# First hidden-layer group's products moved from the score banks to the four-bank ring, with matching waits and a 512-byte shift of the upper attention buffers

A Trainium2 kernel in raw Bass, reviewed for correctness before it was run.

## The reference

~~~python
import numpy as np
import jax
import jax.numpy as jnp
def _softmax(x, axis=-1):
    return jax.nn.softmax(x, axis=axis)
def _gelu(x):
    return jax.nn.gelu(x, approximate=True)
def _silu(x):
    return jax.nn.silu(x)
def _sigmoid(x):
    return jax.nn.sigmoid(x)
def _layernorm(x, axis=-1, eps=1e-05):
    m = jnp.mean(x, axis=axis, keepdims=True)
    v = jnp.var(x, axis=axis, keepdims=True)
    return (x - m) / jnp.sqrt(v + eps)
def _scatter_add(tgt, idx, src, axis=0):
    return tgt.at[idx].add(src)
def _segment_sum(src, seg, n):
    return jax.ops.segment_sum(src, seg, n)
kernel_name = 'mk_flamingo_gated_d1_seqx_r2_4c112f'
def setup_inputs(seed: int=0):
    np.random.seed(seed)
    _w = jnp.asarray
    def _rec_inputs():
        import jax
        import jax.numpy as jnp
        _rk = jax.random.key(seed)
        x = -0.0002928 + 1 * jax.random.normal(jax.random.fold_in(_rk, 1), (8, 224, 512), jnp.float32)
        _lenS = 224 - jax.random.randint(jax.random.fold_in(_rk, 7), (8,), 0, max(1, 224 // 4) + 1, jnp.int32)
        _lenS2 = 750 - jax.random.randint(jax.random.fold_in(_rk, 8), (8,), 0, max(1, 750 // 4) + 1, jnp.int32)
        _ctx_1024P = jax.random.normal(jax.random.fold_in(_rk, 11), (8, 16, 512), jnp.float32)
        _ctx_1024c = jax.random.dirichlet(jax.random.fold_in(_rk, 511), 0.3 * jnp.ones((16,), jnp.float32), (8, 750))
        _ctx_1024t = jnp.einsum('bsk,bkd->bsd', _ctx_1024c, _ctx_1024P)
        _ctx_1024t = _ctx_1024t * jax.lax.rsqrt(jnp.mean(jnp.square(_ctx_1024t)) + 1e-12) * 0.953939
        ctx_1024 = -1.39393e-06 + 0.999914 * (_ctx_1024t + 0.3 * jax.random.normal(jax.random.fold_in(_rk, 611), (8, 750, 512), jnp.float32))
        _g = jax.random.normal(jax.random.fold_in(_rk, 9001), (2, 1), jnp.float32)
        _g = jnp.sign(_g) * jnp.maximum(jnp.abs(_g), 1.0) + (_g == 0) * 1.0
        g_xattn = _g[0]
        g_ffn = _g[1]
        return (x, ctx_1024, g_xattn, g_ffn)
    x, ctx_1024, g_xattn, g_ffn = _rec_inputs()
    def _L0_xattn_setup():
        import jax, jax.numpy as jnp
        import numpy as np
        QUERY_DIM = 512
        CONTEXT_DIM = 512
        HEADS = 8
        DIM_HEAD = 64
        INNER = HEADS * DIM_HEAD
        SCALE = DIM_HEAD ** (-0.5)
        key = jax.random.key(seed)
        ks = jax.random.split(key, 7)
        B, N, M = (2, 1024, 1024)
        x = jax.random.normal(ks[0], (B, N, QUERY_DIM), dtype=jnp.float32)
        context = jax.random.normal(ks[1], (B, M, CONTEXT_DIM), dtype=jnp.float32)
        Wq = jax.random.normal(ks[2], (QUERY_DIM, INNER), dtype=jnp.float32) * QUERY_DIM ** (-0.5)
        Wk = jax.random.normal(ks[3], (CONTEXT_DIM, INNER), dtype=jnp.float32) * CONTEXT_DIM ** (-0.5)
        Wv = jax.random.normal(ks[4], (CONTEXT_DIM, INNER), dtype=jnp.float32) * CONTEXT_DIM ** (-0.5)
        Wo = jax.random.normal(ks[5], (INNER, QUERY_DIM), dtype=jnp.float32) * INNER ** (-0.5)
        bo = jax.random.normal(ks[6], (QUERY_DIM,), dtype=jnp.float32) * 0.01
        return {'x': x, 'context': context, 'Wq': Wq, 'Wk': Wk, 'Wv': Wv, 'Wo': Wo, 'bo': bo}
    _L0_xattn_all = _L0_xattn_setup()
    _L0_xattn_in = {k: v for k, v in _L0_xattn_all.items() if k in ('Wq', 'Wk', 'Wv', 'Wo', 'bo')}
    del _L0_xattn_all
    def _L0_ffn_setup():
        import jax, jax.numpy as jnp
        import numpy as np
        TEMPERATURE = 0.5
        CAPACITY_FACTOR = 1.25
        TOP_K = 1
        key = jax.random.key(seed)
        ks = jax.random.split(key, 5)
        B, S, D, H, E = (4, 1024, 512, 1024, 8)
        s = 0.02
        return {'x': jax.random.normal(ks[0], (B, S, D), jnp.float32), 'gate_w': jax.random.normal(ks[1], (E, D), jnp.float32) * s, 'gate_b': jnp.zeros((E,), jnp.float32), 'rms_w': jnp.ones((E,), jnp.float32), 'w1': jax.random.normal(ks[2], (E, D, H), jnp.float32) * s, 'b1': jnp.zeros((E, H), jnp.float32), 'w2': jax.random.normal(ks[3], (E, H, D), jnp.float32) * s, 'b2': jnp.zeros((E, D), jnp.float32)}
    _L0_ffn_all = _L0_ffn_setup()
    _L0_ffn_in = {k: v for k, v in _L0_ffn_all.items() if k in ('gate_w', 'gate_b', 'rms_w', 'w1', 'b1', 'w2', 'b2')}
    del _L0_ffn_all
    return {'x': x, 'ctx_1024': ctx_1024, 'g_xattn': g_xattn, 'g_ffn': g_ffn, 'L0_xattn_Wq': _L0_xattn_in['Wq'], 'L0_xattn_Wk': _L0_xattn_in['Wk'], 'L0_xattn_Wv': _L0_xattn_in['Wv'], 'L0_xattn_Wo': _L0_xattn_in['Wo'], 'L0_xattn_bo': _L0_xattn_in['bo'], 'L0_ffn_gate_w': _L0_ffn_in['gate_w'], 'L0_ffn_gate_b': _L0_ffn_in['gate_b'], 'L0_ffn_rms_w': _L0_ffn_in['rms_w'], 'L0_ffn_w1': _L0_ffn_in['w1'], 'L0_ffn_b1': _L0_ffn_in['b1'], 'L0_ffn_w2': _L0_ffn_in['w2'], 'L0_ffn_b2': _L0_ffn_in['b2']}
def reference(x, ctx_1024, g_xattn, g_ffn, L0_xattn_Wq, L0_xattn_Wk, L0_xattn_Wv, L0_xattn_Wo, L0_xattn_bo, L0_ffn_gate_w, L0_ffn_gate_b, L0_ffn_rms_w, L0_ffn_w1, L0_ffn_b1, L0_ffn_w2, L0_ffn_b2):
    import jax
    import jax.numpy as jnp
    def _L0_xattn_ref(x, context, Wq, Wk, Wv, Wo, bo):
        import jax, jax.numpy as jnp
        import numpy as np
        QUERY_DIM = 512
        CONTEXT_DIM = 512
        HEADS = 8
        DIM_HEAD = 64
        INNER = HEADS * DIM_HEAD
        SCALE = DIM_HEAD ** (-0.5)
        B, N, _ = x.shape
        M = context.shape[1]
        q = (x @ Wq).reshape(B, N, HEADS, DIM_HEAD)
        k = (context @ Wk).reshape(B, M, HEADS, DIM_HEAD)
        v = (context @ Wv).reshape(B, M, HEADS, DIM_HEAD)
        sim = jnp.einsum('bihd,bjhd->bhij', q.astype(jnp.float32), k.astype(jnp.float32)) * SCALE
        attn = jax.nn.softmax(sim, axis=-1).astype(v.dtype)
        out = jnp.einsum('bhij,bjhd->bihd', attn, v).reshape(B, N, INNER)
        return out @ Wo + bo
    def _L0_ffn_ref(x, gate_w, gate_b, rms_w, w1, b1, w2, b2):
        import jax, jax.numpy as jnp
        import numpy as np
        TEMPERATURE = 0.5
        CAPACITY_FACTOR = 1.25
        TOP_K = 1
        B, S, D = x.shape
        E = gate_w.shape[0]
        xf = x.reshape(-1, D)
        N = xf.shape[0]
        logits = xf @ gate_w.T + gate_b
        eps = jnp.finfo(logits.dtype).eps
        ms = jnp.mean(logits * logits, axis=-1, keepdims=True)
        logits = logits * jax.lax.rsqrt(ms + eps) * rms_w
        gates = jax.nn.softmax(logits / TEMPERATURE, axis=-1)
        g, idx = jax.lax.top_k(gates, TOP_K)
        g, idx = (g[:, 0], idx[:, 0])
        capacity = min(int(np.ceil(N * TOP_K / E * CAPACITY_FACTOR)), N)
        counts = jnp.zeros((E,), jnp.int32).at[idx].add(1)
        active = (counts > 0) & (capacity >= 1)
        mask = active[idx].astype(gates.dtype)
        masked = g * mask
        norm_g = masked / (masked + 1e-06)
        h = jax.nn.gelu(jnp.einsum('nd,edh->neh', xf, w1) + b1, approximate=False)
        y = jnp.einsum('neh,ehd->ned', h, w2) + b2
        out = (y * norm_g[:, None, None]).sum(axis=1)
        return out.reshape(B, S, D)
    x = x + jnp.tanh(g_xattn[0]) * _L0_xattn_ref(_layernorm(x, axis=-1), ctx_1024, L0_xattn_Wq, L0_xattn_Wk, L0_xattn_Wv, L0_xattn_Wo, L0_xattn_bo)
    x = x + jnp.tanh(g_ffn[0]) * _L0_ffn_ref(_layernorm(x, axis=-1), L0_ffn_gate_w, L0_ffn_gate_b, L0_ffn_rms_w, L0_ffn_w1, L0_ffn_b1, L0_ffn_w2, L0_ffn_b2)
    return x
_drawn_inputs = setup_inputs
def setup_inputs(seed=0):
    import zlib
    import numpy as np
    out = dict(_drawn_inputs(seed))
    spreads = {'L0_ffn_gate_b': (0.0, 0.8),
     'L0_ffn_rms_w': (1.0, 0.6),
     'L0_ffn_b1': (0.0, 0.1),
     'L0_ffn_b2': (0.0, 0.1)}
    factors = {'L0_xattn_bo': 8.0, 'L0_ffn_gate_w': 8.0}
    for name, (base, spread) in spreads.items():
        noise = np.random.default_rng([zlib.crc32(name.encode()), seed]).standard_normal(out[name].shape)
        drawn = base * np.exp(spread * noise) if base else spread * noise
        out[name] = jnp.asarray(drawn.astype(out[name].dtype))
    for name, factor in factors.items():
        out[name] = (out[name] * factor).astype(out[name].dtype)
    return out
~~~

## The kernel before

This version passed the check below.

Parts that the change does not touch are left out, as marked.

~~~python
from contextlib import ExitStack
import concourse.bass as bass
from concourse import mybir
ALU = mybir.AluOpType
ACT = mybir.ActivationFunctionType
F32 = mybir.dt.float32
F32R = mybir.dt.float32r
AX = mybir.AxisListType
P = 128
B, NQ, D = 8, 224, 512
NK = 750
H, DH = 8, 64
G = 4
KC = D // P
QT = NQ // 2
KT = NK // 6
NKT = NK // KT
SK = NK // 3
HALVES = [(0, 376), (376, NK)]
HK = 376
N = B * NQ
NE, HID = 8, 1024
HT = HID // P
TT = N // P
NP = 2
PT = TT // NP
NA = PT + 4
XB = 3
TH = PT * P // 2
JS = HT // 2
GATE_STEPS = 16
X_MIXED = ["P7", "P5", "P6", "P4"]
BLOCKS = [(0, 0), (1, 1), (1, 0), (0, 1)]
MIX = ["P1", "P6", "P2", "P7", "P5", "P4", "P3"]
W_OF = {"P1": 0, "P2": 1, "P4": 2, "P5": 3, "P6": 4, "P7": 5, "P3": 6}
BANK_OF = {"P1": 0, "P6": 1, "P2": 2, "P7": 1, "P5": 0, "P4": 2, "P3": 1}
SUMS = ["U2", "C11", "U3", "C22", "V", "C21", "C12"]
NS = len(SUMS)
NM = len(MIX)
TURNS = [(0, 0, 1), (1, 0, 0)]
RESULTS = {(1, 0, 0): {4: 0, 6: 1}, (1, 0, 1): {3: 2}, (1, 0, 2): {3: 3, 6: 4}, (1, 0, 3): {3: 5, 6: 6}}
POOL_LOWS = 4
LN_EPS = 1e-5
RMS_EPS = 1.1920928955078125e-07
TEMPERATURE = 0.5
NORM_EPS = 1e-6
def number(item, b):
    kind, db = item[0], item[1]
    n = b + db
    if kind == "B":
        return item[2] + 1
    if kind == "C":
        return n * KC + (item[2] * 2 + item[3] + 1)
    if kind in ("X", "O", "Y"):
        return n * 2 + (item[2] + 1)
    if kind == "K":
        return n * 8 + (item[2] * 4 + item[4] * 2 + item[3] + 1)
    if kind == "Q":
        return n * 4 + (item[2] * 2 + item[3] + 1)
    if kind == "V":
        return n * 12 + (item[2] * 6 + item[3] + 1)
    if kind == "T":
        return n * 24 + (item[2] * 3 + item[3] + 1)
    if kind in "SRM":
        return n * 16 + (item[2] * 2 + item[3] + 1)
    assert kind in "PD"
    return n * 8 + (item[2] + 1)
SCALER = ("act", "pool")
LATE_HEAD = 4
BANKED = "XKQVTOYPB"
RING = 4
Y_BANKS = (3, 0)
def plan(text):
    items = []
    for word in text.split():
        db = {"<": -1, ">": 1}.get(word[1:2], 0)
        items.append((word[0], db, *(int(n) for n in word[1 + abs(db):].split(".") if n)))
    return items
HEAD_PLAN = plan("""
    N0 C0.0 C0.1 L0.0 L0.1 A0.0 A0.1 K0.0.0 C1.0 N1 X0 C1.1 X1 N2 K0.1.0 K0.0.1 Q0.0 K0.1.1 S0.0 N3 N4 V0.0 Q0.1
    S0.1 S1.0 R0.0 N5 V0.1 N6 V0.2 M0.0 M0.1 V0.3 V0.4 R0.1 V0.5 N7 S1.1
""")
BODY_PLAN = plan("""
    D<7 R1.0 K1.0.0 T0.0 R1.1 Q1.0 K1.1.0 T0.1 T0.2 M1.0 S2.0 S2.1 O<0 D0 P0 M1.1 R2.0 L<1.0 A<1.0 T1.0 K1.0.1
    R2.1 O<1 T1.1 S3.0 S3.1 L<1.1 T1.2 K1.1.1 R3.0 Y<0 M2.0 A<1.1 V1.0 M2.1 V1.1 D1 P1 R3.1 T2.0 T2.1 T2.2 M3.0
    S4.0 S4.1 R4.0 P2 D2 M3.1 R4.1 V1.2 C>0.0 Y<1 V1.3 T3.0 L>0.0 T3.1 T3.2 C>0.1 Q1.1 M4.0 V1.4 M4.1 A>0.0 P3
    S5.0 S5.1 D3 L>0.1 V1.5 R5.0 V>0.0 T4.0 R5.1 M5.0 T4.1 T4.2 X>0 S6.0 S6.1 C>1.0 A>0.1 R6.0 V>0.1 V>0.2 K>0.0.0
    X>1 K>0.1.0 R6.1 P4 M5.1 D4 T5.0 T5.1 C>1.1 M6.0 T5.2 S7.0 M6.1 S7.1 D5 P5 K>0.0.1 R7.0 T6.0 R7.1 Q>0.0 V>0.3
    M7.0 T6.1 T6.2 S>0.0 S>0.1 M7.1 Q>0.1 K>0.1.1 V>0.4 R>0.0 P6 D6 T7.0 T7.1 M>0.0 T7.2 V>0.5 R>0.1 S>1.0 P7
    M>0.1 S>1.1
""")
END_PLAN = plan("""
    M1.0 R1.0 D<7 T0.0 K1.0.0 K1.1.0 T0.1 K1.0.1 T0.2 R1.1 Q1.0 S2.0 S2.1 R2.0 M1.1 O<0 P0 D0 L<1.0 T1.0 V1.0 R2.1
    M2.0 V1.1 T1.1 M2.1 T1.2 S3.0 S3.1 O<1 D1 A<1.0 P1 L<1.1 T2.0 A<1.1 Z R3.0 T2.1 Y<0 R3.1 M3.0 K1.1.1 V1.2 M3.1
    S4.0 T2.2 Q1.1 R4.0 S4.1 P2 F G0 D2 V1.3 V1.4 T3.0 Y<1 T3.1 G1 T3.2 M4.0 S5.0 G2 M4.1 S5.1 G3 R4.1 W0.0 P3 V1.5
    R5.0 R5.1 W0.1 D3 U0 T4.0 T4.1 T4.2 S6.0 R6.0 M5.0 S6.1 M5.1 B0 U1 W0.2 R6.1 P4 U2 W0.3 U3 T5.0 T5.1 M6.0 T5.2
    D4 S7.0 S7.1 P5 M6.1 R7.0 T6.0 D5 T6.1 T6.2 R7.1 M7.0 M7.1 U4 P6 U5 U6 W0.4 H0 T7.0 T7.1 D6 T7.2 H1 P7 D7 H2
    H3 H4 O0 O1 W1.0 W1.1 W1.2 H5 H6 L1.0 L1.1 W1.3 A1.0 A1.1 W1.4
""")
WEIGHT_PIECES = [("wk", 0), ("wq", 0), ("wv", 0), ("wk", 1), ("wq", 1), ("wv", 1), ("wo", 0), ("wo", 1)]
POOL_PIECES = (3, 4, 5, 6, 7)
GW = G * DH
def scaler(item, b):
    return "act" if isinstance(b, int) and b == B - 1 and item[2] >= LATE_HEAD else SCALER[item[3]]
def banks(plan, before):
    def in_turn(items):
        items = [i for i in items if i[0] in BANKED]
# ... lines 108 to 118 left out
def flamingo_kernel(nc, x, ctx, g_xattn, g_ffn, Wq, Wk, Wv, Wo, bo, gate_w, gate_b, rms_w, w1, b1, w2, b2, out,
                    x2_scratch, xt_scratch):
    FIRST, MIDDLE, LAST = [i for i in BODY_PLAN if i[1] >= 0], BODY_PLAN, END_PLAN
# ... lines 122 to 128 left out
    with ExitStack() as st:
        def sem(name):
            return st.enter_context(nc.semaphore(name))
        def alloc(stack, name, shape, dt=F32):
            return stack.enter_context(nc.sbuf_tensor(name, shape, dt))
# ... lines 134 to 137 left out
        w2_stage = alloc(st, "w2_stage", [P, 2, D])
        w2s = [alloc(st, "w2s0", [P, 2, 2, D], F32R), None]
        ps = [st.enter_context(nc.psum_tensor(f"bank{i}", [P, 512], F32)) for i in range(RING)]
        ps_scores = [st.enter_context(nc.psum_tensor(f"scores{i}", [P, 4, 256], F32)) for i in range(2)]
        with ExitStack() as att:
            def a(name, shape, dt=F32):
                return alloc(att, name, shape, dt)
            wk = a("wk", [P, 2, KC, D], F32R)
            wv = a("wv", [P, 2, KC, D], F32R)
            ctxT = a("ctxT", [P, 2, KC, NK], F32R)
            wq = a("wq", [P, 2, KC, D], F32R)
            kst, vst, qst = [None] * 2, [None] * 2, [None] * 2
            kst[0] = a("keys0", [P, G, NK], F32R)
            vst[0] = a("values0", [P, NKT, G // 2, 4, DH], F32R)
            qst[0] = a("queries0", [P, 2, G, NQ], F32R)
            ctx_raw = a("ctx_raw", [P, KC, HK])
            xnT = a("xnT", [P, 2, KC, NQ], F32R)
            with ExitStack() as staging:
                ctx_head = alloc(staging, "ctx_head", [P, KC, NK - HK])
            kst[1] = a("keys1", [P, G, NK], F32R)
            vst[1] = a("values1", [P, NKT, G // 2, 4, DH], F32R)
            qst[1] = a("queries1", [P, 2, G, NQ], F32R)
            wo = a("wo", [P, 2, KC, D], F32R)
            with ExitStack() as staging:
                w_raw = alloc(staging, "w_raw", [P, len(WEIGHT_PIECES), KC, GW])
            probs = a("probs", [P, 4, NK])
            probsT = a("probsT", [P, 2, 3, 2 * NQ], F32R)
            att_tmp = a("att_tmp", [P, NQ])
            att_sum = a("att_sum", [P, NQ])
            attT = a("attT", [P, 2, H // 2, NQ], F32R)
            xres = a("xres", [P, 2, D])
            yT = a("yT", [P, 2, KC, QT])
            xa = a("xa", [P, 2, D])
            stats = a("stats", [P, 4, 6])
            mean_var = a("mean_var", [P, 4, 2])
            rstd = a("rstd", [P, 4])
# ... lines 174 to 177 left out
        ffn = st
        x_raw = alloc(ffn, "x_raw", [P, KC, 2 * TH])
        xs = alloc(ffn, "xs", [P, NM, 2, 2, TH], F32R)
        h_full = alloc(ffn, "h_full", [P, 4, TH])
        b2_sum = alloc(ffn, "b2_sum", [P, D])
        x_mix = alloc(ffn, "x_mix", [P, 3, 2, TH])
        w1s = [alloc(ffn, "w1s0", [P, 2, NM, 2, P], F32R), None]
        w1_stage = alloc(ffn, "w1_stage", [P, 8, 2, P])
        h_sum = alloc(ffn, "h_sum", [P, 5, TH])
        hs = [alloc(ffn, "hs0", [P, 2, 2, 2 * TH], F32R), None]
        w1s[1] = alloc(ffn, "w1s1", [P, 2, NM, 2, P], F32R)
# ... lines 189 to 227 left out
        w1_loaded, w1_step, w1_split = sem("w1_loaded"), sem("w1_step"), sem("w1_split")
        w2_loaded, w2_hi, w2_split = sem("w2_loaded"), sem("w2_hi"), sem("w2_split")
        mix_psum, p1_out, sum_out = sem("mix_psum"), sem("p1_out"), sem("sum_out")
        h_hi, h_act, h_split = sem("h_hi"), sem("h_act"), sem("h_split")
        y_psum, y_added = sem("y_psum"), sem("y_added")
        gate_psum, gate_copied, gate_tr = sem("gate_psum"), sem("gate_copied"), sem("gate_tr")
        gate_step, gate_pow, gate_exp = sem("gate_step"), sem("gate_pow"), sem("gate_exp")
        gate_split = sem("gate_split")
        x2_loaded = [sem(f"x2_loaded{i}") for i in range(XB)]
        x2_last_loaded = sem("x2_last_loaded")
        out_ready = sem("out_ready")
        out_stored = [sem(f"out_stored{i}") for i in range(PT)]
        passed = {k: sem(f"{k}_waits_passed") for k in ("sp", "act", "dve", "pool")}
        block = st.enter_context(nc.Block())
        mb = [ps_scores[i // 2][:, 2 * (i % 2):2 * (i % 2) + 2, :].rearrange("p a n -> p (a n)") for i in range(4)]
        def x_source(i):
            name = MIX[i]
            if name in ("P7", "P6", "P4"):
                return x_mix[:, ("P7", "P6", "P4").index(name)]
            kc, half = {"P1": (0, 0), "P2": (2, 0), "P3": (2, 1), "P5": (0, 1)}[name]
            return x_raw[:, kc:kc + 2, half * TH:(half + 1) * TH]
        def upto(m, g, c):
            p, e, j = g
            return e * (JS * m) + (m * (p * NE * JS + j) + c)
        def at(g, there):
            return isinstance(g[1], int) and g == there
        def results_of(g):
            return RESULTS.get(g, {}) if isinstance(g[1], int) else {}
        def turns(g):
            return isinstance(g[1], int) and g in TURNS
        def early(g, back):
            p, e, j = g
            return isinstance(e, int) and (p * NE + e) * JS + j < back
        def previous(g):
            p, e, j = g
            if j == 0 and isinstance(e, int) and e == 0:
                return (p - 1, NE - 1, JS - 1) if p else None
            return p, e, j - 1
        def following(g):
# ... lines 267 to 269 left out
            if isinstance(e, int) and e == NE - 1:
                return (p + 1, 0, 0) if p + 1 < NP else None
            return p, e + 1, 0
        def steps(eng, run, begin=(0, 0, 0)):
# ... lines 274 to 288 left out
        def _(sp):
# ... lines 290 to 347 left out
            def load_x_raw(p):
                for half in range(2):
                    kc = slice(2 * half, 2 * half + 2)
                    sp.dma_start(x_raw[:, kc, :], xt_scratch.rearrange("p c b q -> p c (b q)")[
                        :, kc, 2 * TH * p:2 * TH * (p + 1)]).then_inc(x_raw_loaded, 16)
            def load_x2(k):
                if k >= XB:
# ... lines 355 to 361 left out
            def load_first():
                sp.wait_ge(in_psum["K"], number(("K", 0, 1, 1, 1), B - 1))
                for qt in range(2):
                    sp.wait_ge(yT_stored[qt], 16 * (B // NP))
                load_x_raw(0)
                sp.wait_ge(in_psum["S"], number(("S", 0, G - 1, 1), B - 1))
                load_w1((0, 0, 0))
                sp.dma_start(b1T[:, :], b1).then_inc(b1_loaded, 16)
            def batch(name, plan, b):
# ... lines 371 to 382 left out
                for qt in range(2):
# ... lines 384 to 387 left out
                    if name != "last":
                        if name != "first":
                            sp.wait_ge(in_psum["Y"], number(("Y", -1, qt), b))
                            alone(sp, passed["sp"])
                        sp.wait_ge(in_psum["X"], number(("X", 0, qt), b))
                        alone(sp, passed["sp"])
                        load_x(b + 1, qt)
                if name != "last":
                    load_ctx(b + 1, 1)
            batches(sp, batch)
            sp.wait_ge(in_psum["Q"], number(("Q", 0, 1, 1), B - 1))
            sp.dma_start(b2_rows, b2).then_inc(b2_loaded, 16)
            load_w1((0, 0, 1))
# ... lines 401 to 412 left out
            def step(g):
# ... lines 414 to 429 left out
                if at(g, (0, NE - 1, 2)):
                    sp.wait_ge(gate_tr, 1)
                    for k in range(XB):
                        load_x2(k)
                if at(g, (1, 0, 3)):
                    sp.wait_ge(x_split, NM + POOL_LOWS)
                    sp.wait_ge(x_split_pool, NM - POOL_LOWS)
# ... lines 437 to 444 left out
        def _(pe):
            def three(bank, parts, first=True, last=True):
                n, total = 0, 3 * len(parts)
                for s, m in parts:
                    for i, j in ((0, 0), (0, 1), (1, 0)):
                        mm = pe.matmul(bank, s[i], m[j], start=first and n == 0, stop=last and n == total - 1)
                        n += 1
                return mm
            def transposes(bank, tile, rows, cols):
                for c in range(KC):
                    t = pe.transpose(bank[:, c * rows:(c + 1) * rows], tile[0:rows, c * cols:(c + 1) * cols],
                                     ident[0:rows, 0:rows])
                return t
            def make(item, b, bank_table):
                kind = item[0]
                if kind in "RMDLAWGUZCNF":
                    return
                if kind == "H":
                    return product((0, 0, 0), item[2])
                n = number(item, b)
                if kind in BANKED:
                    i, before = bank_table[item]
                    bank = ps[i]
                    if before is not None:
                        pe.wait_ge(lo_out[before[0]], number(before, b))
                db = item[1]
                if kind == "X":
                    pe.wait_ge(ln_out, n_ln(0, b + db, item[2]))
                    last = transposes(bank, xa[:, item[2], :], QT, P)
                elif kind == "Y":
                    pe.wait_ge(ln_out, n_ln(1, b + db, item[2]))
                    last = transposes(bank, xa[:, item[2], :], QT, P)
                elif kind == "K":
                    _, _, g, p, half = item
                    k0, k1 = HALVES[half]
                    cols = slice((2 * g + p) * P, (2 * g + p + 1) * P)
                    keys = slice(k0, k1)
                    for c in range(KC):
                        pe.wait_ge(lo_out["C"], number(("C", db, half, c // 2), b))
                        last = three(bank[:, 0:k1 - k0], [([wk[:, s, c, cols] for s in range(2)],
                                                           [ctxT[:, s, c, keys] for s in range(2)])],
# ... lines 486 to 536 left out
                    qt = item[2]
                    pe.wait_ge(att_lo, (b + db + 1) * (H // 2))
                    rows = slice(qt * QT, (qt + 1) * QT)
                    last = three(bank[0:QT, :], [([attT[:, s, c, rows] for s in range(2)],
                                                  [wo[:, s, c, :] for s in range(2)]) for c in range(KC)])
                elif kind == "B":
                    pe.wait_ge(b2_loaded, 16)
                    pe.wait_ge(small_set, 1)
                    last = pe.matmul(bank[:, :], ones8, b2_rows, start=True, stop=True)
                last.then_inc(in_psum[kind], 1)
            def product(g, i):
                name = MIX[i]
                p, e, j = g
                if i == 0:
                    pe.wait_ge(w1_split, upto(2, g, 2))
                    if at(g, (0, 0, 0)):
                        pe.wait_ge(exp_out, 16 * B)
                if at(g, (p, 0, 0)):
                    if p and i >= POOL_LOWS:
                        pe.wait_ge(x_split_pool, i - POOL_LOWS + 1)
                    else:
                        pe.wait_ge(x_split, p * NM + i + 1)
                last_reader = {"P1": (-1, "V"), "P6": (-1, "C12"), "P2": (-1, "C21"),
                               "P7": (0, "U2"), "P4": (0, "C11"), "P3": (0, "U3")}.get(name)
                if last_reader and not (last_reader[0] and early(g, 1)):
                    pe.wait_ge(sum_out, upto(NS, g, NS * last_reader[0] + SUMS.index(last_reader[1]) + 1))
                if name == "P5":
                    pe.wait_ge(p1_out, upto(1, g, 1))
                n = 0
                for kc in range(2):
                    for s, m in ((0, 0), (0, 1), (1, 0)):
                        mm = pe.matmul(mb[BANK_OF[name]][:, 0:TH], w1s[j % 2][:, s, W_OF[name], kc, :],
                                       xs[:, i, m, kc, :], start=n == 0, stop=n == 5)
                        n += 1
                mm.then_inc(mix_psum, 1)
            def second(g, t):
                p, e, j = g
                if t == 0:
                    pe.wait_ge(w2_split, upto(1, g, 1))
                    pe.wait_ge(h_split, upto(4, g, 3))
                if t == 3:
                    pe.wait_ge(h_split, upto(4, g, 4))
                if early(g, 1) and t < RING:
                    if t == 0:
                        pe.wait_ge(lo_out["B"], 1)
                        pe.wait_ge(lo_out["P"], B * H)
                        pe.wait_ge(lo_out["O"], B * 2)
                else:
                    if at(g, (0, 0, 1)) and t < 2:
                        pe.wait_ge(lo_out["Y"], B * 2 - 1 + t)
                    pe.wait_ge(y_added, upto(NM, g, t - 3))
                bank = ps[(3 * j + t) % RING]
                n = 0
                for ht in range(2):
                    for s, m in ((0, 0), (0, 1), (1, 0)):
                        mm = pe.matmul(bank[:, :], hs[j % 2][:, s, ht, t * P:(t + 1) * P], w2s[j % 2][:, m, ht, :],
                                       start=n == 0, stop=n == 5)
                        n += 1
                mm.then_inc(y_psum, 1)
            def last_y(qt):
                pe.wait_ge(ln_out, n_ln(1, B - 1, qt))
                pe.wait_ge(y_added, qt + 4)
                transposes(ps[Y_BANKS[qt]], xa[:, qt, :], QT, P).then_inc(in_psum["Y"], 1)
            pe.wait_ge(consts_set, 3)
            def weights_split(n):
# ... lines 602 to 606 left out
            def early_items(plan):
                for item in plan:
                    if item[0] in "KQV" and item[1] == 0:
                        weights_split(WEIGHT_PIECES.index((f"w{item[0].lower()}", item[2])) + 1)
                    elif item[0] == "T":
                        weights_split(6)
# ... lines 613 to 624 left out
            def gate(p, part):
                if part < 2:
# ... lines 627 to 634 left out
                    for name, kc in terms:
                        for c in range(2):
                            for s in range(2):
                                mm = pe.matmul(mb[3][:, 0:TH], gate_st[:, kc + c, :], xs[:, MIX.index(name), s, c, :],
                                               start=n == 0, stop=n == 4 * len(terms) - 1)
                                n += 1
                    mm.then_inc(gate_psum, 1)
                else:
                    pe.wait_ge(gate_copied, 2 * p + 2)
# ... lines 644 to 667 left out
        def _(dve):
# ... lines 669 to 691 left out
            def drain(item, b, bank_table):
# ... lines 693 to 730 left out
                if kind == "B":
                    dve.wait_ge(in_psum["B"], 1)
                    dve.tensor_copy(b2_sum[:, :], ps[bank_table[item][0]][:, :]).then_inc(lo_out["B"], 1)
                    return
                bank = ps[bank_table[item][0]]
# ... lines 736 to 764 left out
            def special(item, b, bank_table):
                kind, db = item[0], item[1]
                if kind == "S":
                    _, _, h, qt = item[:4]
                    i = (h % 2) * 2 + qt
                    dve.wait_ge(in_psum["S"], number(item, b))
                    dve.tensor_reduce(neg_max[0:QT, i:i + 1], ps_scores[qt][0:QT, 0:3, 0:SK], AX.XY, ALU.max,
                                      negate=True).then_inc(max_out, 1)
# ... lines 773 to 794 left out
                elif kind == "O":
                    qt = item[2]
                    n = number(item, b)
                    dve.wait_ge(in_psum["O"], n)
                    dve.wait_ge(xres_biased, n)
                    dve.scalar_tensor_tensor(xres[0:QT, qt, :], ps[bank_table[item][0]][0:QT, :], tanh_g[0:QT, 0:1],
                                             xres[0:QT, qt, :], ALU.mult, ALU.add).then_inc(lo_out["O"], 1)
            dve.wait_ge(consts_set, 3)
            for item in HEAD_PLAN:
                drain(item, 0, bank_of["head"])
            dve.wait_ge(bo_loaded, 16)
            dve.wait_ge(tanh_done, 1)
            dve.tensor_scalar(bo_t[:, :], bo_t[:, :], tanh_g[:, 0:1], None, ALU.mult).then_inc(bo_scaled, 1)
            def split_x(p, i):
                dve.wait_ge(x_hi, p * NM + i + 1)
                sub(xs[:, i, 1], x_source(i), xs[:, i, 0]).then_inc(x_split, 1)
            def h_sums(g, name):
                product, other, q, after = {"U2": ("P6", 4, 3, None), "C11": ("P2", 4, 0, None),
                                            "U3": ("P7", 3, 2, None), "C22": ("P5", 2, 1, "U3"),
                                            "V": ("P5", 3, 3, "U3"), "C21": ("P4", 2, 2, "C22"),
                                            "C12": ("P3", 3, 3, "V")}[name]
                dve.wait_ge(mix_psum, upto(NM, g, MIX.index(product) + 1))
                if after:
                    dve.wait_ge(sum_out, upto(NS, g, SUMS.index(after) + 1))
                elif not early(g, 1):
                    dve.wait_ge(h_act, upto(4, g, q - 3))
                if name == "C22" and not early(g, 1):
                    dve.wait_ge(h_act, upto(4, g, -2))
                if name == "U2":
                    dve.wait_ge(p1_out, upto(1, g, 1))
                dve.tensor_tensor(h_sum[:, q, :], mb[BANK_OF[product]][:, 0:TH], h_sum[:, other, :],
                                  ALU.add).then_inc(sum_out, 1)
            def h_low(g, q):
                ht, half = BLOCKS[q]
                cols = slice(half * TH, (half + 1) * TH)
                dve.wait_ge(h_act, upto(4, g, q + 1))
                sub(hs[g[2] % 2][:, 1, ht, cols], h_full[:, q, :], hs[g[2] % 2][:, 0, ht, cols]).then_inc(h_split, 1)
            def add_up(g, t):
                p, e, j = g
                first = isinstance(e, int) and (e, j) == (0, 0)
                dve.wait_ge(y_psum, upto(NM, g, t + 1))
                k = (p * PT + t) % NA
                if first and p and t >= NA - PT:
                    dve.wait_ge(out_stored[k], 16)
                dve.tensor_tensor(acc[:, k, :], ps[(3 * j + t) % RING][:, :], b2_sum[:, :] if first else acc[:, k, :],
                                  ALU.add).then_inc(y_added, 1)
            def result(p, k):
                n = p * PT + k
                dve.wait_ge(y_added, upto(NM, (p, NE - 1, JS - 1), k + 1))
                if p == 0:
                    dve.wait_ge(x2_loaded[k % XB], 16 * (k // XB + 1))
                    x2 = x2_tile[:, k % XB, :]
                else:
                    dve.wait_ge(x2_last_loaded, 16)
                    x2 = x2_last[:, k, :]
                dve.scalar_tensor_tensor(acc[:, n % NA, :], acc[:, n % NA, :], token_gate[:, k:k + 1], x2,
                                         ALU.mult, ALU.add).then_inc(out_ready, 1)
            def sums(g, i):
                for name in {1: ("U2",), 2: ("C11",), 3: ("U3",), 4: ("C22", "V"), 5: ("C21",), 6: ("C12",)}.get(i, ()):
                    h_sums(g, name)
                for q in {3: (0,), 5: (1,)}.get(i, ()):
                    h_low(g, q)
            def tiles(g, before):
                for t in range(PT):
                    if before:
# ... lines 860 to 933 left out
        def _(act):
            def copy(dst, src, scale=1.0):
                return act.activation(dst, src, ACT.Copy, scale=scale)
            def hi(item, b, bank_table):
# ... lines 938 to 948 left out
                if kind == "N":
                    name, g = WEIGHT_PIECES[item[2]]
                    if item[2] not in POOL_PIECES:
                        w = {"wk": wk, "wq": wq, "wv": wv}[name]
                        act.wait_ge(w_loaded[item[2]], 16)
                        copy(w[:, 0, :, g * GW:(g + 1) * GW], w_raw[:, item[2]]).then_inc(w_hi, 1)
                    return
                if kind == "C":
# ... lines 957 to 962 left out
                    act.wait_ge(ctx_loaded[half][pair], 16)
                    copy(ctxT[:, 0, c, k0:k1], src[:, c, 0:k1 - k0]).then_inc(hi_out["C"], 1)
                    return
                if kind == "H":
# ... lines 967 to 970 left out
                if kind == "S":
# ... lines 972 to 974 left out
                    if not (isinstance(b, int) and n <= 4):
                        act.wait_ge(in_psum["T"], number(("T", db, h, 2), b) - 6)
                        act.wait_ge(inv_out, n - 4)
                    act.activation(probs[0:QT, i, :].rearrange("p (a k) -> p a k", a=3),
# ... lines 979 to 981 left out
                if kind == "P":
                    here, there = (0, 64) if item[2] % 2 == 0 else (64, 0)
                    act.wait_ge(in_psum["P"], n)
                    if not (isinstance(b, int) and n <= 2):
                        act.wait_ge(lo_out["P"], n - 2)
                    copy(att_tmp[here:here + 64, :],
                         ps[bank_table[item][0]][there:there + 64, 0:NQ]).then_inc(hi_out["P"], 1)
                    return
                bank = ps[bank_table[item][0]]
                act.wait_ge(in_psum[kind], n)
                if kind == "X":
                    if db:
                        act.wait_ge(in_psum["Q"], number(("Q", 0, 1, 1), b))
                    cols = slice(item[2] * QT, (item[2] + 1) * QT)
                    last = copy(xnT[:, 0, :, cols], bank[:, 0:KC * QT].rearrange("p (c k) -> p c k", c=KC))
                elif kind == "Y":
                    if not (isinstance(b, int) and b + db == 0):
                        act.wait_ge(yT_stored[item[2]], (b + db) * 16)
                    copy(yT[:, item[2]], bank[:, 0:KC * QT].rearrange("p (c k) -> p c k", c=KC)).then_inc(lo_out["Y"], 1)
                    return
                elif kind == "K":
# ... lines 1003 to 1007 left out
                elif kind == "Q":
                    _, _, g, p = item
                    for odd in range(2):
                        for to in range(2):
                            last = copy(qst[g][64 * to:64 * to + 64, 0, 2 * p + odd, :],
                                        bank[64 * odd:64 * odd + 64, 0:NQ], scale=DH ** -0.5)
                elif kind == "V":
                    _, _, g, t = item
                    last = copy(vst[g][0:KT, t, :, 0::3, :],
                                bank[0:KT, 0:G * DH].rearrange("p (a s d) -> p a s d", a=2, s=2))
                elif kind == "T":
                    k = item[3]
                    last = copy(probsT[0:KT, 0, k, :], bank[0:KT, 0:2 * NQ])
                last.then_inc(hi_out[kind], 1)
            def round_x(p, i):
                if MIX[i] in X_MIXED:
                    act.wait_ge(x_mixed, p * 4 + X_MIXED.index(MIX[i]) + 1)
                else:
                    act.wait_ge(x_raw_loaded, 32 * p + 32)
                if p == 0:
                    act.wait_ge(in_psum["V"], number(("V", 0, 1, 5), B - 1))
                    act.wait_ge(in_psum["Q"], number(("Q", 0, 1, 1), B - 1))
                    act.wait_ge(in_psum["S"], number(("S", 0, G - 1, 1), B - 1))
                else:
                    act.wait_ge(mix_psum, upto(NM, (0, NE - 1, JS - 1), i + 1))
                copy(xs[:, i, 0], x_source(i)).then_inc(x_hi, 1)
            def keep_p1(g):
                act.wait_ge(mix_psum, upto(NM, g, 1))
                if not early(g, 1):
                    act.wait_ge(sum_out, upto(NS, g, SUMS.index("C11") + 1 - NS))
                    alone(act, passed["act"])
                copy(h_sum[:, 4, :], mb[0][:, 0:TH]).then_inc(p1_out, 1)
            def gelu(g, q):
                p, e, j = g
                ht, half = BLOCKS[q]
                if at(g, (0, 0, 0)) and q == 0:
                    act.wait_ge(b1_loaded, 16)
                act.wait_ge(sum_out, upto(NS, g, SUMS.index(("C11", "C22", "C21", "C12")[q]) + 1))
                src = h_sum[:, q, :]
                if at(g, (0, 0, 0)) and q == 0:
                    act.wait_ge(in_psum["P"], number(("P", 0, H - 1), B - 1))
                if not early(g, 1):
                    act.wait_ge(h_split, upto(4, g, q - 3))
                if not early(g, 2):
                    act.wait_ge(y_psum, upto(NM, g, -NM))
                alone(act, passed["act"])
                bias = b1T[:, bass.ds(e * HT + (ht * JS + j), 1)]
                act.activation(h_full[:, q, :], src, ACT.Gelu, bias=bias)
                act.activation(hs[j % 2][:, 0, ht, half * TH:(half + 1) * TH], src, ACT.Gelu,
                               bias=bias).then_inc(h_act, 1)
            def hidden(g, i):
                if i == 0:
                    keep_p1(g)
                if i in (2, 4, 5, 6):
                    gelu(g, (2, 4, 5, 6).index(i))
            for item in HEAD_PLAN:
                hi(item, 0, bank_of["head"])
            act.wait_ge(g_loaded, 32)
            act.activation(tanh_g[:, :], tanh_g[:, :], ACT.Tanh).then_inc(tanh_done, 1)
            batches(act, lambda name, plan, b: [hi(item, b, bank_of[name]) for item in plan])
            def last_y(qt):
                act.wait_ge(in_psum["Y"], number(("Y", 0, qt), B - 1))
                act.wait_ge(yT_stored[qt], (B - 1) * 16)
                copy(yT[:, qt], ps[Y_BANKS[qt]][:, 0:KC * QT].rearrange("p (c k) -> p c k", c=KC)
                     ).then_inc(lo_out["Y"], 1)
            def step(g):
# ... lines 1074 to 1078 left out
                for i in range(NM):
                    hidden(g, i)
                    if closing and j == 1 and i in (0, 2):
                        half = i // 2
                        act.wait_ge(gate_psum, 2 * p + half + 1)
                        if p:
                            act.wait_ge(out_ready, PT)
                        copy(gate_lt[:, half * TH:(half + 1) * TH], mb[3][0:16, 0:TH]).then_inc(gate_copied, 1)
                    if closing and j == 2 and i == 6:
                        act.wait_ge(gate_step, GATE_STEPS * p + 10)
# ... lines 1089 to 1095 left out
        def _(pool):
# ... lines 1097 to 1106 left out
            def handle(item, b):
# ... lines 1108 to 1115 left out
                elif kind == "D" and item[2] % 2:
# ... lines 1117 to 1119 left out
                    if pair == 0 and not (isinstance(b, int) and b == 0):
                        pool.wait_ge(in_psum["O"], (b + db) * 2)
                    alone(pool, passed["pool"])
                    pool.tensor_copy(attT[:, 0, pair, :], att_sum[:, :]).then_inc(att_hi, 1)
# ... lines 1124 to 1128 left out
                elif kind == "G":
                    pool.wait_ge(in_psum["S"], number(("S", 0, G - 1, 1), B - 1))
                    mix_x(0, item[2])
                elif kind == "W":
                    if item[2]:
                        pool.wait_ge(in_psum["P"], number(("P", 0, H - 1), B - 1))
                    elif item[3] == 1:
                        pool.wait_ge(in_psum["P"], number(("P", 0, G - 1), B - 1))
                    w1_part((0, 0, item[2]), item[3])
                elif kind == "F":
                    split_w2((0, 0, 0))
                elif kind == "Z":
                    pool.wait_ge(in_psum["Q"], number(("Q", 0, 1, 1), B - 1))
                    pool.memset(ones8, 1.0).then_inc(small_set, 1)
                elif kind == "C" and db:
# ... lines 1144 to 1146 left out
                    if pair == 0:
                        pool.wait_ge(in_psum["K"], number(("K", 0, 1, 1, half), b))
                        pool.wait_ge(in_psum["V"], number(("V", 0, 1, 5 if half else 3), b))
                    pool.wait_ge(ctx_loaded[half][pair], (b + db) * 16 + 16)
                    alone(pool, passed["pool"])
# ... lines 1152 to 1274 left out
_INS = ['x', 'ctx_1024', 'g_xattn', 'g_ffn', 'L0_xattn_Wq', 'L0_xattn_Wk', 'L0_xattn_Wv', 'L0_xattn_Wo',
        'L0_xattn_bo', 'L0_ffn_gate_w', 'L0_ffn_gate_b', 'L0_ffn_rms_w', 'L0_ffn_w1', 'L0_ffn_b1', 'L0_ffn_w2',
        'L0_ffn_b2']
def kernel(**inputs):
# ... lines 1279 to 1284 left out
    for name in _INS:
# ... lines 1286 to 1299 left out
        args.append(nc.dram_tensor(f"in_{name}", a.shape, _mybir.dt.from_np(a.dtype), kind="ExternalInput").ap())
    args.append(nc.dram_tensor("out_0", (B, NQ, D), F32, kind="ExternalOutput").ap())
    args.append(nc.dram_tensor("x2_scratch", (B, NQ, D), F32, kind="Internal").ap())
    args.append(nc.dram_tensor("xt_scratch", (P, KC, B, NQ), F32, kind="Internal").ap())
# ... lines 1304 to 1307 left out
~~~

## The change

The seven Strassen-style products of the first feed-forward group no longer have to wait for the last softmax exponentials to release the score banks. They become ordinary ring items: `H` joins `BANKED`, and each bank is handed on once `p1_out` or the last sum that reads the product has been counted. From group (0, 0, 1) onward the products return to the score banks, and the `exp_out` wait moves there. A 512-byte pad above `keys1` keeps `hs0` clear of `values1`, so the first gelu needs only the last score matmul instead of the last probability-value product.

~~~diff
--- before.py
+++ after.py
@@ -34,8 +34,9 @@
 MIX = ["P1", "P6", "P2", "P7", "P5", "P4", "P3"]
 W_OF = {"P1": 0, "P2": 1, "P4": 2, "P5": 3, "P6": 4, "P7": 5, "P3": 6}
 BANK_OF = {"P1": 0, "P6": 1, "P2": 2, "P7": 1, "P5": 0, "P4": 2, "P3": 1}
 SUMS = ["U2", "C11", "U3", "C22", "V", "C21", "C12"]
+LAST_SUM = {"P6": "U2", "P2": "C11", "P7": "U3", "P5": "V", "P4": "C21", "P3": "C12"}
 NS = len(SUMS)
 NM = len(MIX)
 TURNS = [(0, 0, 1), (1, 0, 0)]
 RESULTS = {(1, 0, 0): {4: 0, 6: 1}, (1, 0, 1): {3: 2}, (1, 0, 2): {3: 3, 6: 4}, (1, 0, 3): {3: 5, 6: 6}}
@@ -66,9 +67,9 @@
     assert kind in "PD"
     return n * 8 + (item[2] + 1)
 SCALER = ("act", "pool")
 LATE_HEAD = 4
-BANKED = "XKQVTOYPB"
+BANKED = "XKQVTOYPBH"
 RING = 4
 Y_BANKS = (3, 0)
 def plan(text):
     items = []
@@ -154,8 +155,9 @@
             xnT = a("xnT", [P, 2, KC, NQ], F32R)
             with ExitStack() as staging:
                 ctx_head = alloc(staging, "ctx_head", [P, KC, NK - HK])
             kst[1] = a("keys1", [P, G, NK], F32R)
+            a("above_keys1", [P, P])
             vst[1] = a("values1", [P, NKT, G // 2, 4, DH], F32R)
             qst[1] = a("queries1", [P, 2, G, NQ], F32R)
             wo = a("wo", [P, 2, KC, D], F32R)
             with ExitStack() as staging:
@@ -239,8 +241,12 @@
         out_stored = [sem(f"out_stored{i}") for i in range(PT)]
         passed = {k: sem(f"{k}_waits_passed") for k in ("sp", "act", "dve", "pool")}
         block = st.enter_context(nc.Block())
         mb = [ps_scores[i // 2][:, 2 * (i % 2):2 * (i % 2) + 2, :].rearrange("p a n -> p (a n)") for i in range(4)]
+        def product_bank(g, name):
+            if at(g, (0, 0, 0)):
+                return ps[bank_of["last"][("H", 0, MIX.index(name))][0]]
+            return mb[BANK_OF[name]]
         def x_source(i):
             name = MIX[i]
             if name in ("P7", "P6", "P4"):
                 return x_mix[:, ("P7", "P6", "P4").index(name)]
@@ -458,16 +464,23 @@
             def make(item, b, bank_table):
                 kind = item[0]
                 if kind in "RMDLAWGUZCNF":
                     return
-                if kind == "H":
-                    return product((0, 0, 0), item[2])
-                n = number(item, b)
+                if kind != "H":
+                    n = number(item, b)
                 if kind in BANKED:
                     i, before = bank_table[item]
                     bank = ps[i]
-                    if before is not None:
+                    if before is not None and before[0] == "H":
+                        name = MIX[before[2]]
+                        if name == "P1":
+                            pe.wait_ge(p1_out, 1)
+                        else:
+                            pe.wait_ge(sum_out, SUMS.index(LAST_SUM[name]) + 1)
+                    elif before is not None:
                         pe.wait_ge(lo_out[before[0]], number(before, b))
+                if kind == "H":
+                    return product((0, 0, 0), item[2])
                 db = item[1]
                 if kind == "X":
                     pe.wait_ge(ln_out, n_ln(0, b + db, item[2]))
                     last = transposes(bank, xa[:, item[2], :], QT, P)
@@ -548,25 +561,25 @@
                 name = MIX[i]
                 p, e, j = g
                 if i == 0:
                     pe.wait_ge(w1_split, upto(2, g, 2))
-                    if at(g, (0, 0, 0)):
+                    if at(g, (0, 0, 1)):
                         pe.wait_ge(exp_out, 16 * B)
                 if at(g, (p, 0, 0)):
                     if p and i >= POOL_LOWS:
                         pe.wait_ge(x_split_pool, i - POOL_LOWS + 1)
                     else:
                         pe.wait_ge(x_split, p * NM + i + 1)
                 last_reader = {"P1": (-1, "V"), "P6": (-1, "C12"), "P2": (-1, "C21"),
                                "P7": (0, "U2"), "P4": (0, "C11"), "P3": (0, "U3")}.get(name)
-                if last_reader and not (last_reader[0] and early(g, 1)):
+                if last_reader and not early(g, 1 - last_reader[0]):
                     pe.wait_ge(sum_out, upto(NS, g, NS * last_reader[0] + SUMS.index(last_reader[1]) + 1))
-                if name == "P5":
+                if name == "P5" and not early(g, 1):
                     pe.wait_ge(p1_out, upto(1, g, 1))
                 n = 0
                 for kc in range(2):
                     for s, m in ((0, 0), (0, 1), (1, 0)):
-                        mm = pe.matmul(mb[BANK_OF[name]][:, 0:TH], w1s[j % 2][:, s, W_OF[name], kc, :],
+                        mm = pe.matmul(product_bank(g, name)[:, 0:TH], w1s[j % 2][:, s, W_OF[name], kc, :],
                                        xs[:, i, m, kc, :], start=n == 0, stop=n == 5)
                         n += 1
                 mm.then_inc(mix_psum, 1)
             def second(g, t):
@@ -580,8 +593,9 @@
                     if t == 0:
                         pe.wait_ge(lo_out["B"], 1)
                         pe.wait_ge(lo_out["P"], B * H)
                         pe.wait_ge(lo_out["O"], B * 2)
+                        pe.wait_ge(sum_out, NS)
                 else:
                     if at(g, (0, 0, 1)) and t < 2:
                         pe.wait_ge(lo_out["Y"], B * 2 - 1 + t)
                     pe.wait_ge(y_added, upto(NM, g, t - 3))
@@ -821,9 +835,9 @@
                 if name == "C22" and not early(g, 1):
                     dve.wait_ge(h_act, upto(4, g, -2))
                 if name == "U2":
                     dve.wait_ge(p1_out, upto(1, g, 1))
-                dve.tensor_tensor(h_sum[:, q, :], mb[BANK_OF[product]][:, 0:TH], h_sum[:, other, :],
+                dve.tensor_tensor(h_sum[:, q, :], product_bank(g, product)[:, 0:TH], h_sum[:, other, :],
                                   ALU.add).then_inc(sum_out, 1)
             def h_low(g, q):
                 ht, half = BLOCKS[q]
                 cols = slice(half * TH, (half + 1) * TH)
@@ -1035,18 +1049,18 @@
                 act.wait_ge(mix_psum, upto(NM, g, 1))
                 if not early(g, 1):
                     act.wait_ge(sum_out, upto(NS, g, SUMS.index("C11") + 1 - NS))
                     alone(act, passed["act"])
-                copy(h_sum[:, 4, :], mb[0][:, 0:TH]).then_inc(p1_out, 1)
+                copy(h_sum[:, 4, :], product_bank(g, "P1")[:, 0:TH]).then_inc(p1_out, 1)
             def gelu(g, q):
                 p, e, j = g
                 ht, half = BLOCKS[q]
                 if at(g, (0, 0, 0)) and q == 0:
                     act.wait_ge(b1_loaded, 16)
                 act.wait_ge(sum_out, upto(NS, g, SUMS.index(("C11", "C22", "C21", "C12")[q]) + 1))
                 src = h_sum[:, q, :]
                 if at(g, (0, 0, 0)) and q == 0:
-                    act.wait_ge(in_psum["P"], number(("P", 0, H - 1), B - 1))
+                    act.wait_ge(in_psum["S"], number(("S", 0, H - 1, 1), B - 1))
                 if not early(g, 1):
                     act.wait_ge(h_split, upto(4, g, q - 3))
                 if not early(g, 2):
                     act.wait_ge(y_psum, upto(NM, g, -NM))
~~~

## The check

The check is the build for the chip, then a run in the instruction-level simulator with its race detector on. The run must end, and the outputs must be finite and agree with the reference within bounds. The ways it can end:

A. it passes
B. a data race: two accesses to the same memory (SBUF, PSUM or DRAM) that nothing orders, a PSUM bank conflict among them
C. a semaphore race: a wait that different increments can meet, or an increment or clear that is not ordered with a wait and can change what the wait sees
D. deadlock or hang: instructions wait on each other for ever, whether the build finds the cycle, the simulator stops, or the run times out
E. NaN or inf turns up in an output or on the way
F. wrong values: finite, but they differ from the reference by more than the check allows
G. a read of memory that was never written or still holds another tile's data, or an access out of bounds
H. the build refuses the kernel: no space, an operand or instruction that the hardware rules do not allow, or a check of the builder such as low-precision accumulation
I. the chip stops the program with an error

## The review, before the run

**Ring order (least trusted, because the body of `banks` is not shown).** `END_PLAN` held 51 banked items and now holds 58. If banks go round robin over four, the predecessors at the end of the plan are:
- H0 after T6.0, and H1 after H0.
- P7 after T7.0, H2 after T7.1, and H3 after T7.2.
- H4 after H1, and O0 after P7.
- O1 after H2, H5 after H3, and H6 after H4.

T, P and O predecessors use `lo_out` as before. H predecessors take the new branch:
- H1 waits `p1_out` ≥ 1.
- H4 (predecessor P6) waits `sum_out` ≥ 1.
- O1 (predecessor P2) waits `sum_out` ≥ 2.
- H5 (predecessor P7) waits `sum_out` ≥ 3.
- H6 (predecessor P5) waits `sum_out` ≥ 5.

`LAST_SUM` matches `h_sums`. P5 is read by C22 and then V, and V is the one listed. DVE issues the sums in `SUMS` order, so the counts are exact.

**Deadlock.** Each wait names work that stands earlier in every engine's plan.
- H1 needs `keep_p1`, which needs only `mix_psum` 1.
- H4 needs U2, which needs H1 and `p1_out`.
- H6 needs V. DVE first runs `h_low(0)`, which needs gelu 0, which needs C11 and so only H2.
- O0 and O1 depend on P7, D7 and C11, none of which needs H5 or H6.

No cycle was found.

**Release of the ring to `second`.** For (0,0,0), t = 0 waits for B, P and O, and now `pe.wait_ge(sum_out, NS)`. That covers the readers of H5 and H6 whichever banks they hold. P1's bank was handed to H1 under `p1_out`. Tiles 4 to 6 wait on `y_added`. `Y_BANKS` (3, 0) are still guarded by `y_added` 4 and 5. The Trainium skill's PSUM page requires accesses by different engines to one bank and quadrant to be ordered, and these waits do that.

**Score banks.** The first product written there is (0,0,1) P1, behind `exp_out` ≥ 16·B. `early(g, 1 - last_reader[0])` gives 2 for previous-group readers and 1 for same-group readers. Group 1 therefore skips only waits on group 0, which never used `mb`, and keeps the U2, C11 and U3 waits. P5 waits for `p1_out` from group 1 onward. All three users, `product`, `h_sums` and `keep_p1`, go through `product_bank`.

**SBUF overlay.** Offsets are from the common base, and the two stacks were summed separately.
- `keys1` is 117792–129792, the pad runs to 130304, and `values1` starts at 130304.
- `hs0` is 115968–130304, so it covers the tail of `xnT`, `keys1` and the pad, and stops exactly at `values1`.
- `keys1` is last read by S7.1 and `xnT` by Q1.1, which PE issues earlier. The new wait on S7.1 is sufficient.
- `h_full` lies over `wq`, also finished by then.
- ACT passes `in_psum["P"]` for P7 in its plan before gelu 0 anyway.
- `w1s1` (130304–144640) covers `values1` and part of `queries1`. Its pool writes for (0,0,1) still wait for P7.

Tensors above that point shift by 512 bytes. The feed-forward tensors placed over them are partly hidden. A new overlap with `xres`, `yT` or `xa` would need an early-written tensor just above them, and those three only move away from anything below.

**Shapes and uninitialised reads.** A product is [128, 448] in a 512-column bank, begins with `start=n == 0`, and writes every element that is read. `number` is not called for H in `make`. The key `("H", 0, i)` is what `plan` produces.

**Space.** The pad costs 512 bytes on the attention stack only. The exact slack cannot be seen.

**Numerics.** Operands and summation order are unchanged.

Chances: A 80%, B 9%, C 2%, D 4%, E 0.5%, F 1.5%, G 1%, H 1.5%, I 0.5%.

Forecast: A

## The result

The version failed with a data race.

~~~text
RaceCondition: Single-core race (core 0)
READ(h_sum) without proper synchronization with prior op WRITE(h_sum) which is DVE instruction #1030, but this READ is only synchronized with DVE instructions through #1029.
Prior Instruction I-7061 : DVE TensorTensor wait:S[p1_out]>=1 out=[dt.float32@h_sum_set+1344:[[2240, 128], [1, 448]]] in=[dt.float32@bank3_set:[[512, 128], [1, 448]], dt.float32@h_sum_set+1792:[[2240, 128], [1, 448]]] op=AluOpType.add  update:S[sum_out]++1
Current Instruction I-7067 : DVE TensorTensor wait:S[mix_psum]>=4 out=[dt.float32@h_sum_set+896:[[2240, 128], [1, 448]]] in=[dt.float32@bank2_set:[[512, 128], [1, 448]], dt.float32@h_sum_set+1344:[[2240, 128], [1, 448]]] op=AluOpType.add  update:S[sum_out]++1
~~~

## The repair

A later version passed the same check. Against the failing version:

~~~diff
--- before.py
+++ after.py
@@ -822,18 +822,20 @@
             def split_x(p, i):
                 dve.wait_ge(x_hi, p * NM + i + 1)
                 sub(xs[:, i, 1], x_source(i), xs[:, i, 0]).then_inc(x_split, 1)
             def h_sums(g, name):
                 product, other, q, after = {"U2": ("P6", 4, 3, None), "C11": ("P2", 4, 0, None),
                                             "U3": ("P7", 3, 2, None), "C22": ("P5", 2, 1, "U3"),
                                             "V": ("P5", 3, 3, "U3"), "C21": ("P4", 2, 2, "C22"),
                                             "C12": ("P3", 3, 3, "V")}[name]
                 dve.wait_ge(mix_psum, upto(NM, g, MIX.index(product) + 1))
+                if name == "U3" and at(g, (0, 0, 0)):
+                    after = "U2"
                 if after:
                     dve.wait_ge(sum_out, upto(NS, g, SUMS.index(after) + 1))
                 elif not early(g, 1):
                     dve.wait_ge(h_act, upto(4, g, q - 3))
                 if name == "C22" and not early(g, 1):
                     dve.wait_ge(h_act, upto(4, g, -2))
                 if name == "U2":
                     dve.wait_ge(p1_out, upto(1, g, 1))
                 dve.tensor_tensor(h_sum[:, q, :], product_bank(g, product)[:, 0:TH], h_sum[:, other, :],
~~~

## Why

**The fault.** `U3` adds product P7 to `h_sum[:, 3, :]`, and `U2` writes that slot. Their rows in `h_sums` are `"U2": ("P6", 4, 3, None)` and `"U3": ("P7", 3, 2, None)`. Both have `after` set to `None`. For group (0, 0, 0), `early(g, 1)` is true, so the `elif` branch adds nothing. The only wait that `h_sums` issues for `U3` is then on `mix_psum`, at `MIX.index("P7") + 1` = 4.

The message shows this pair. One slot of `h_sum` is 448 floats.
- I-7061 reads offset 1792 (slot 4), writes 1344 (slot 3) and waits `p1_out` ≥ 1. That is `U2`.
- I-7067 reads 1344 (slot 3), writes 896 (slot 2) and waits `mix_psum` ≥ 4. That is `U3`.

Both run on DVE, and no wait proves that the first has finished when the second reads.

**Why it was ordered before.** P6 and P7 both had score bank 1. `product` therefore made PE wait for `U2` before it wrote P7, through the entry `"P7": (0, "U2")`. Under the old test `not (last_reader[0] and early(g, 1))`, an offset of 0 kept that wait even in the first group: `sum_out` ≥ `upto(NS, g, 1)` = 1. A `mix_psum` count of 4 therefore implied that `U2` was done. A wait written to free a bank also carried the data dependency from `U2` to `U3`.

**What the change removed.** The new test `not early(g, 1 - last_reader[0])` gives `early((0, 0, 0), 1)`, which is 0 < 1. The `U2` wait is skipped for the first group.

The ring does not replace it. The message has P6 in bank3 and P7 in bank2, so P7 does not reuse P6's bank. A round-robin count over the end of `END_PLAN` agrees with these banks. It gives T7.2 as the predecessor of H3, which is product P7, and H1 (product P6) as the predecessor of H4, which is P5. The new `sum_out` ≥ 1 wait in `make` thus comes before P5, one product too late for `U3`. `mix_psum` can now reach 4 with `U2` unproven.

The other sums keep their order. `C22` and `V` have `after` set to `"U3"`, `C21` has `"C22"`, and `C12` has `"V"`. `C11` reads slot 4, and DVE had already waited for `p1_out` at `U2`. From (0, 0, 1) onward `early(g, 1)` is false, so the `U2` wait before P7 is back.

**The repair.** `if name == "U3" and at(g, (0, 0, 0)):` sets `after = "U2"`. DVE then waits `sum_out` ≥ `upto(NS, g, 1)` = 1, and `U2` makes the first increment of `sum_out`. This puts the real dependency on its consumer, so it is a cure and does not merely silence the check. The repair has no other changed lines. The ring, the 512-byte pad and the new gelu wait stay as they were, and that version passed.

Keeping the old `last_reader` test for offset 0 would also order the pair, but it would make PE wait again before P7 (not run).

The evidence does not say which instruction #1029 is, and the body of `banks` is not printed.

## On a chip

The Trainium skill's VectorE page (DVE Perf Modes) measures stale reads when a VectorE instruction reads what the one just before it wrote with no semaphore, and says one intervening VectorE op removes them. The tables in `sums` and `SUMS` place `C11` between `U2` and `U3`, so harm on the chip looks unlikely, but without the wait nothing in the code guarantees it; no chip run is shown.

## The review in hindsight

The review worked out that the new condition drops waits, but followed only group 1: "Group 1 therefore skips only waits on group 0, which never used `mb`, and keeps the U2, C11 and U3 waits." For group 0 the same condition drops the `U2`, `C11` and `U3` waits themselves, and the review treated those waits purely as bank releases.

It also wrote "DVE issues the sums in `SUMS` order, so the counts are exact." That settles what a semaphore value means. It does not show that one sum's output has landed before a later sum reads it. No `h_sum` slot was traced.

The tuples in `h_sums` showed the gap. `U3` reads slot 3, `U2` writes it, and `U3` has `after` set to `None`. The review's own bank list finished it: H3, which is product P7, after T7.2, and "H4 (predecessor P6) waits `sum_out` ≥ 1", which comes after product P7.

Its checks of the ring hand-over, deadlock and SBUF overlay agree with the repaired version, which passed with those lines unchanged.

## What to carry to other kernels

When a change moves data to other banks and drops the waits that guarded the old ones, list everything each dropped wait proved, not only the reuse of the bank. A consumer may rely on it through another engine, as `U3` relied on PE's wait for `U2` behind `mix_psum`. For each VectorE, ScalarE or GpSimd instruction that reads an earlier result of its own engine, find the wait or explicit drain that covers that result, since issue order does not count as one here. Work the first trip out separately when the condition treats it specially.
